# A change to a kernel

A Trainium2 kernel in Tile for eight cores. Each change is traced through the code before it is run; then its result is given, and at the end why.

## The inputs

From the reference program:

~~~python
kernel_name = 'mk_xattn_seq_d1_seqx_r8_5d478d'
_drawn_inputs = setup_float32
def setup_float32(seed: int=0):
    np.random.seed(seed)
    _w = jnp.asarray
    def _rec_inputs():
        import jax
        import jax.numpy as jnp
        _rk = jax.random.key(0)
        x = -0.0002928 + 1 * jax.random.normal(jax.random.fold_in(_rk, 1), (1, 1024, 128), jnp.float32)
        _lenS = 1024 - jax.random.randint(jax.random.fold_in(_rk, 7), (1,), 0, max(1, 1024 // 4) + 1, jnp.int32)
        _lenS2 = 6404 - jax.random.randint(jax.random.fold_in(_rk, 8), (1,), 0, max(1, 6404 // 4) + 1, jnp.int32)
        _ctx_1024P = jax.random.normal(jax.random.fold_in(_rk, 11), (1, 16, 128), jnp.float32)
        _ctx_1024c = jax.random.dirichlet(jax.random.fold_in(_rk, 511), 0.3 * jnp.ones((16,), jnp.float32), (1, 6404))
        _ctx_1024t = jnp.einsum('bsk,bkd->bsd', _ctx_1024c, _ctx_1024P)
        _ctx_1024t = _ctx_1024t * jax.lax.rsqrt(jnp.mean(jnp.square(_ctx_1024t)) + 1e-12) * 0.953939
        ctx_1024 = -1.39393e-06 + 0.999914 * (_ctx_1024t + 0.3 * jax.random.normal(jax.random.fold_in(_rk, 611), (1, 6404, 128), jnp.float32))
        return (x, ctx_1024)
    x, ctx_1024 = _rec_inputs()
    def _L0_xattn_setup():
        import jax, jax.numpy as jnp
        import numpy as np
        N_HEADS, D_MODEL, D_K, D_V = (16, 128, 64, 64)
        B, S = (2, 256)
        key = jax.random.key(0)
        k = jax.random.split(key, 7)
        s = 1.0 / np.sqrt(D_MODEL)
        return {'input_Q': jax.random.normal(k[0], (B, S, D_MODEL), jnp.float32), 'input_K': jax.random.normal(k[1], (B, S, D_MODEL), jnp.float32), 'input_V': jax.random.normal(k[2], (B, S, D_MODEL), jnp.float32), 'W_Q': jax.random.normal(k[3], (D_MODEL, N_HEADS * D_K), jnp.float32) * s, 'W_K': jax.random.normal(k[4], (D_MODEL, N_HEADS * D_K), jnp.float32) * s, 'W_V': jax.random.normal(k[5], (D_MODEL, N_HEADS * D_V), jnp.float32) * s, 'W_O': jax.random.normal(k[6], (N_HEADS * D_V, D_MODEL), jnp.float32) * s}
    _L0_xattn_all = _L0_xattn_setup()
    _L0_xattn_in = {k: v for k, v in _L0_xattn_all.items() if k in ('W_Q', 'W_K', 'W_V', 'W_O')}
    del _L0_xattn_all
    return {'x': x, 'ctx_1024': ctx_1024, 'L0_xattn_W_Q': _L0_xattn_in['W_Q'], 'L0_xattn_W_K': _L0_xattn_in['W_K'], 'L0_xattn_W_V': _L0_xattn_in['W_V'], 'L0_xattn_W_O': _L0_xattn_in['W_O']}
def setup_float32(seed=0):
    import zlib
    import numpy as np
    out = dict(_drawn_inputs(seed))
    spreads = {}
    factors = {}
    for name, (base, spread) in spreads.items():
        noise = np.random.default_rng([zlib.crc32(name.encode()), seed]).standard_normal(out[name].shape)
        drawn = base * np.exp(spread * noise) if base else spread * noise
        out[name] = jnp.asarray(drawn.astype(out[name].dtype))
    for name, factor in factors.items():
        out[name] = (out[name] * factor).astype(out[name].dtype)
    return out
def setup_inputs():
    return {k: jnp.asarray(v).astype(jnp.bfloat16) for k, v in setup_float32(0).items()}
~~~

## The kernel

This version passes the check below.

~~~python
import contextlib
import concourse.bass as bass
import concourse.tile as tile
from concourse import mybir
from concourse.masks import make_identity
BF = mybir.dt.bfloat16
F32 = mybir.dt.float32
I32 = mybir.dt.int32
AF = mybir.ActivationFunctionType
ALU = mybir.AluOpType
ET = mybir.EngineType
NQ, D, NK = 1024, 128, 6404
NT = 50
NREM = NK - NT * 128
NJ = 8
CORES = [list(range(8))]
CHUNKS = [4] * 12 + [2]
STARTS = [sum(CHUNKS[:i]) for i in range(len(CHUNKS))]
QBS = [256, 256, 256, 128, 128]
NB = len(QBS)
L0 = 10
FLAG_B = 2
SAFE_SCORE = 64.0
BOUND_LIMIT = (8.0 * SAFE_SCORE) ** 2
SPLIT_A, SPLIT_B = [42, 43, 44, 45], [46, 47, 48, 49]
QOFF = [sum(QBS[:i]) for i in range(NB)]
def input_shard_spec():
    ax = ("core_a", "core_b", "hbm")
    return {
        "L0_xattn_W_Q": (None, ax),
        "L0_xattn_W_K": (None, ax),
        "L0_xattn_W_V": (None, ax),
    }
def where(t):
    for i in range(len(CHUNKS) - 1, -1, -1):
        if t >= STARTS[i]:
            return i, t - STARTS[i]
def group_len(b):
    return 2 if b == 0 else 768 // QBS[b]
def places(b, n):
    w = QBS[b]
    if n * w < 768:
        return [[(h, a * w) for h in range(2)] for a in range(n)]
    m = 512 // w
    return [[(h, a * w) if a < m else (2, (h * (n - m) + a - m) * w) for h in range(2)] for a in range(n)]
def groups_of(b):
    n = group_len(b)
    if b == 3:
        return [list(range(g, g + 6)) for g in range(0, 42, 6)] + [list(range(42, 46)), list(range(46, 50))]
    if b == NB - 1:
        return [list(range(g, g + 6)) for g in range(0, 42, 6)] + [SPLIT_A, SPLIT_B]
    return [list(range(g, min(g + n, NT))) for g in range(0, NT, n)]
def units(b, ts):
    if ts is SPLIT_A:
        u = []
        for a in range(4):
            u += [(ts[a], 0, 0, a * 128), (ts[a], 1, 1, a * 128)]
        return u + [(t, 0, 2, a * 128) for a, t in enumerate(SPLIT_B)]
    if ts is SPLIT_B:
        return [(t, 1, 0, a * 128) for a, t in enumerate(ts)]
    return [(t, h, *pl[h]) for t, pl in zip(ts, places(b, len(ts))) for h in range(2)]
def kernel(tc: tile.TileContext, ins: dict, outs: list) -> None:
    nc = tc.nc
    x_d = ins["x"][0]
    c_d = ins["ctx_1024"][0]
    out_d = outs[0][0]
    x_v = x_d.rearrange("(j p) d -> p j d", j=NJ)
    o_v = out_d.rearrange("(j p) d -> p j d", j=NJ)
    with contextlib.ExitStack() as es:
        cp = es.enter_context(tc.sbuf_pool(name="const", bufs=1))
        wp = es.enter_context(tc.sbuf_pool(name="work", bufs=14))
        ep = es.enter_context(tc.sbuf_pool(name="ep", bufs=2))
        pa = es.enter_context(tc.psum_pool(name="pacc", bufs=1))
        first_es, rest_es = contextlib.ExitStack(), contextlib.ExitStack()
        pm0 = first_es.enter_context(tc.psum_pool(name="pm0", bufs=1))
        pp0 = first_es.enter_context(tc.psum_pool(name="ps0", bufs=2))
        pools = {}
        es.enter_context(tc.manual_schedule(engines={ET.PE, ET.Activation, ET.DVE, ET.SP}))
        ident = cp.tile([128, 128], BF, name="ident")
        wq = cp.tile([128, 128], BF, name="wq")
        wk = cp.tile([128, 128], BF, name="wk")
        wv = cp.tile([128, 128], BF, name="wv")
        wo = cp.tile([128, 8, 128], BF, name="wo")
        x_sb = cp.tile([128, NJ, 128], BF, name="x_sb")
        xT0 = cp.tile([128, 256], BF, name="xT0")
        xT1 = cp.tile([128, 768], BF, name="xT1")
        qT0 = cp.tile([128, 256], BF, name="qT0")
        qT1 = cp.tile([128, 768], BF, name="qT1")
        ctail = cp.tile([128, NREM], BF, name="ctail")
        cT_t = [cp.tile([128, n, 128], BF, name=f"cT{i}") for i, n in enumerate(CHUNKS)]
        kT_t = [cp.tile([128, n, 128], BF, name=f"kT{i}") for i, n in enumerate(CHUNKS)]
        v_t = [cp.tile([128, n, 2, 65], BF, name=f"v{i}") for i, n in enumerate(CHUNKS)]
        warm = cp.tile([128, 1], F32, name="warm")
        wsrc = cp.tile([128, 512], BF, name="wsrc")
        zk = cp.tile([128, 184], BF, name="zk")
        crep = cp.tile([128, 32, NREM], BF, name="crep")
        vrep = cp.tile([64, 2, 65], BF, name="vrep")
        vmask = cp.tile([64, 16], BF, name="vmask")
        vl = cp.tile([64, 8, 2, 65], BF, name="vl")
        pls = [cp.tile([64, 128], BF, name=f"pl{i}") for i in range(2)]
        wid = [QBS[b] + (2 if b == FLAG_B else 0) for b in range(NB)]
        rbuf = [cp.tile([128, 8, wid[b]], BF, name=f"rbuf{b}") for b in range(NB)]
        sbuf = [cp.tile([128, wid[b]], BF, name=f"sbuf{b}") for b in range(NB)]
        sbuf4b = cp.tile([128, 128], BF, name="sbuf4b")
        wo1 = cp.tile([128, 128], BF, name="wo1")
        woc = cp.tile([128, 8, 128], BF, name="woc")
        xc = cp.tile([128, 2, 128], BF, name="xc")
        eps = cp.tile([128, 1], F32, name="eps")
        qz = cp.tile([128, 2, 768], BF, name="qz")
        bo = cp.tile([128, 128], BF, name="bo")
        ones = cp.tile([128, 128], BF, name="ones")
        ksum = cp.tile([128, len(CHUNKS) * 128 + 8], BF, name="ksum")
        qsq = cp.tile([128, 1024], BF, name="qsq")
        mxs = cp.tile([128, 6], F32, name="mxs")
        bnd = cp.tile([128, 2], F32, name="bnd")
        bad = cp.tile([128, 1], I32, name="bad")
        def q_ap(b):
            return qT0[:] if b == 0 else qT1[:, QOFF[b] - 256:QOFF[b] - 256 + QBS[b]]
        nc.gpsimd.dma_start(out=wk[:], in_=ins["L0_xattn_W_K"][:, :])
        make_identity(nc, ident[:])
        nc.scalar.dma_start(out=wq[:], in_=ins["L0_xattn_W_Q"][:, :])
        nc.scalar.dma_start(out=wv[:], in_=ins["L0_xattn_W_V"][:, :])
        nc.vector.memset(wsrc[:, 0:128], 0.0)
        nc.vector.memset(warm[:], 1.0)
        nc.vector.memset(wsrc[:, 128:512], 0.0)
        for i, n in enumerate(CHUNKS):
            nc.vector.memset(v_t[i][:, :, :, 64:65], 1.0)
        nc.scalar.preload_act_table_set("natural_log_exp_and_others")
        nc.scalar.activation(warm[:], warm[:], AF.Exp)
        hp0 = pa.tile([128, 512], F32, tag="acc1", name="hp0")
        def heat(n, cols=512, hp=None):
            hp = hp0 if hp is None else hp
            for _ in range(n):
                nc.tensor.matmul(hp[:, 0:cols], wsrc[:, 0:128], wsrc[:, 0:cols], start=True, stop=True)
        heat(19, 128)
        def load_c(i):
            n, s = CHUNKS[i], STARTS[i]
            cf = cT_t[i][:].rearrange("p t k -> p (t k)")
            nc.sync.dma_start_transpose(out=cf, in_=c_d[s * 128:(s + n) * 128, :])
        nc.sync.dma_start(out=x_sb[:, 0:2, :], in_=x_v[:, 0:2, :])
        for i in range(len(CHUNKS)):
            load_c(i)
            if i == 2:
                nc.sync.dma_start(out=x_sb[:, 2:4, :], in_=x_v[:, 2:4, :])
            if i == 8:
                nc.sync.dma_start(out=x_sb[:, 4:8, :], in_=x_v[:, 4:8, :])
        nc.sync.dma_start(out=wo[:], in_=ins["L0_xattn_W_O"].rearrange("(r p) d -> p r d", p=128))
        pid = nc.sync.partition_id()
        nc.sync.dma_start(out=wo1[:], in_=ins["L0_xattn_W_O"][bass.ds(pid * 128, 128), :])
        nc.gpsimd.memset(zk[:], 0.0)
        nc.gpsimd.memset(ones[:], 1.0)
        nc.gpsimd.memset(eps[:], 1e-5)
        nc.gpsimd.memset(qz[:], 0.0)
        nc.gpsimd.dma_start(out=ctail[:], in_=c_d[NK - NREM:NK, :].rearrange("k d -> d k"))
        nc.gpsimd.memset(bo[:], 0.0)
        nc.gpsimd.memset(bo[0:64, 0:64], 1.0)
        nc.gpsimd.memset(bo[64:128, 64:128], 1.0)
        nc.gpsimd.memset(vrep[:, :, 64:65], 1.0)
        nc.gpsimd.memset(vmask[:], 1.0)
        nc.gpsimd.affine_select(out=vmask[:], in_=vmask[:], pattern=[[-4, 16]], base=0,
                                channel_multiplier=1, compare_op=ALU.is_ge, fill=0.0)
        nc.gpsimd.affine_select(out=vmask[:], in_=vmask[:], pattern=[[4, 16]], base=3,
                                channel_multiplier=-1, compare_op=ALU.is_ge, fill=0.0)
        nc.gpsimd.tensor_copy(crep[:], ctail[:].unsqueeze(1).to_broadcast([128, 32, NREM]))
        def scratch(tag, dt=F32):
            return pm0.tile([128, 512], dt, tag=tag, name="scratch" + tag)
        def spare(tag, dt=F32):
            return pa.tile([128, 512], dt, tag=tag, name="spare" + tag)
        def score_tile(b):
            if b == 0:
                return pp0.tile([128, 2, 512], F32, tag="s", name="sp0")
            return pools["s"].tile([128, 3, 512], F32, tag="s", name="sp")
        def misc(b, name, dt=F32):
            return pa.tile([128, 512], dt, tag=f"acc{b % 2}", name=name)
        def x_rest(tile, lo):
            xp = tile
            for k in range(2):
                nc.tensor.transpose(xp[:, k * 128:(k + 1) * 128], x_sb[:, 2 + lo // 128 + k, :], ident[:])
            nc.vector.tensor_copy(xT1[:, lo:lo + 256], xp[:, 0:256])
        def q_rest(t, lo, hi):
            nc.tensor.matmul(t[:, 0:hi - lo], wq[:], xT1[:, lo:hi], start=True, stop=True)
            nc.vector.tensor_copy(qT1[:, lo:hi], t[:, 0:hi - lo])
            nc.gpsimd.tensor_copy(qz[0:64, 0, lo:hi], qT1[0:64, lo:hi])
            nc.gpsimd.tensor_copy(qz[64:128, 1, lo:hi], qT1[64:128, lo:hi])
        def k_part(sp, i, lo=0, hi=None, eng="dve"):
            hi = CHUNKS[i] if hi is None else hi
            kp = sp[:, 0:(hi - lo) * 128]
            nc.tensor.matmul(kp, wk[:], cT_t[i][:, lo:hi, :].rearrange("p t k -> p (t k)"), start=True, stop=True)
            kd = kT_t[i][:, lo:hi, :].rearrange("p t k -> p (t k)")
            if eng == "act":
                nc.scalar.copy(kd, kp)
            else:
                nc.vector.tensor_copy(kd, kp)
        def v_part(sp, i, lo=0, hi=None, eng="dve"):
            hi = CHUNKS[i] if hi is None else hi
            vp = sp[:, 0:(hi - lo) * 128].rearrange("p (t h d) -> p t h d", h=2, d=64)
            for t in range(lo, hi):
                nc.tensor.matmul(vp[:, t - lo], cT_t[i][:, t, :], wv[:], start=True, stop=True)
            if eng == "act":
                nc.scalar.copy(v_t[i][:, lo:hi, :, 0:64], vp)
            else:
                nc.vector.tensor_copy(v_t[i][:, lo:hi, :, 0:64], vp)
        def k_norms(i, e):
            n = CHUNKS[i]
            kf = kT_t[i][:].rearrange("p t k -> p (t k)")
            sq = ep.tile([128, 512], BF, tag="sq" if e is nc.vector else "sqp", name="sq")
            e.tensor_tensor(sq[:, 0:n * 128], kf, kf, ALU.mult)
            if n > 2:
                e.tensor_tensor(sq[:, 0:256], sq[:, 0:256], sq[:, 256:512], ALU.add)
            e.tensor_tensor(ksum[:, i * 128:(i + 1) * 128], sq[:, 0:128], sq[:, 128:256], ALU.add)
        def rest_norms():
            o = len(CHUNKS) * 128
            nc.gpsimd.tensor_tensor(ksum[:, o:o + 8], zk[:, 56:64], zk[:, 56:64], ALU.mult)
            nc.gpsimd.tensor_tensor(qsq[:, 0:256], qT0[:], qT0[:], ALU.mult)
            nc.gpsimd.tensor_tensor(qsq[:, 256:1024], qT1[:], qT1[:], ALU.mult)
        def norm_max(k):
            if k < 4:
                src = ksum[:, k * 418:(k + 1) * 418]
            else:
                src = qsq[:, (k - 4) * 512:(k - 3) * 512]
            w = src.shape[1]
            t = misc(2, "nrm")
            nc.tensor.matmul(t[:, 0:w], bo[:], src, start=True, stop=True)
            nc.vector.reduce_max(mxs[:, k:k + 1], t[:, 0:w], axis=mybir.AxisListType.X)
        def bound_flag():
            nc.vector.reduce_max(bnd[:, 0:1], mxs[:, 0:4], axis=mybir.AxisListType.X)
            nc.vector.reduce_max(bnd[:, 1:2], mxs[:, 4:6], axis=mybir.AxisListType.X)
            nc.vector.tensor_tensor(bnd[:, 0:1], bnd[:, 0:1], bnd[:, 1:2], ALU.mult)
            nc.vector.tensor_scalar(sbuf[FLAG_B][:, 256:257], bnd[:, 0:1], BOUND_LIMIT, None, ALU.is_le)
            nc.vector.tensor_scalar(sbuf[FLAG_B][:, 257:258], bnd[:, 0:1], BOUND_LIMIT, None, ALU.is_le)
        def all_flags():
            t = misc(3, "flg")
            nc.tensor.matmul(t[:, 0:8], ones[:], rbuf[FLAG_B][:, :, 256], start=True, stop=True)
            nc.vector.reduce_sum(bnd[:, 1:2], t[:, 0:8], axis=mybir.AxisListType.X)
            nc.vector.tensor_scalar(bad[:], bnd[:, 1:2], 1023.5, None, ALU.is_lt)
        def rem_a():
            t = spare("acc0")
            tk, tv = t[:, 128:128 + NREM], t[:, 0:128]
            nc.tensor.matmul(tk, wk[:], ctail[:], start=True, stop=True)
            nc.tensor.matmul(tv, crep[:].rearrange("p c k -> p (c k)"), wv[:], start=True, stop=True)
            nc.vector.tensor_copy(zk[0:64, 56:60], tk[0:64, :])
            nc.vector.tensor_copy(zk[64:128, 60:64], tk[64:128, :])
            nc.vector.tensor_copy(vrep[:, :, 0:64], tv[0:64, :].rearrange("p (h d) -> p h d", h=2))
            nc.gpsimd.tensor_tensor(vl[:], vrep[:].unsqueeze(1).to_broadcast([64, 8, 2, 65]),
                                    vmask[:].rearrange("p (j h) -> p j h", h=2).unsqueeze(3).to_broadcast([64, 8, 2, 65]),
                                    ALU.mult)
        def rem_b(k, step=0):
            if step == 0:
                rb["t"] = (spare("acc1") if k == 0 else misc(1, "rb"))[:, 0:128]
            t = rb["t"]
            last = 1 if k == 0 else NJ - 1
            for j in (2 * step + 2 * k, 2 * step + 2 * k + 1):
                q = qT0[:, j * 128:(j + 1) * 128] if j < 2 else qT1[:, (j - 2) * 128:(j - 1) * 128]
                nc.tensor.matmul(t, zk[:, 56 - 8 * j:184 - 8 * j], q, start=(j == 2 * k), stop=(j == last))
            if j == last:
                nc.scalar.activation(pls[k][:], t[0:64, :], AF.Exp, scale=0.125)
        rb = {}
        def qk(b, ts):
            n, w = len(ts), QBS[b]
            if b and "s" not in pools:
                first_es.close()
                pools["s"] = rest_es.enter_context(tc.psum_pool(name="ps", bufs=2, reuse_waits="tile"))
            sp = score_tile(b)
            q = q_ap(b)
            if ts is SPLIT_A or ts is SPLIT_B:
                for t, h, k, c in units(b, ts):
                    i, o = where(t)
                    nc.tensor.matmul(sp[:, k, c:c + w], kT_t[i][h * 64:(h + 1) * 64, o, :],
                                     q[h * 64:(h + 1) * 64, :], start=True, stop=True)
                p = wp.tile([128, 3, 512], BF, tag="p", name="p")
                nb = 3 if ts is SPLIT_A else 1
                nc.scalar.activation(p[:, 0:nb, :], sp[:, 0:nb, :], AF.Exp, scale=0.125)
                return p
            pl_ = places(b, n)
            for a, t in enumerate(ts):
                i, o = where(t)
                if pl_[a][0][0] == 2:
                    c, d = pl_[a][0][1], pl_[a][1][1]
                    r = sp[:, 2, :].rearrange("p (h x) -> p h x", h=2)
                    nc.tensor.matmul(r[:, :, c:c + w], kT_t[i][:, o, :],
                                     qz[:, :, QOFF[b] - 256:QOFF[b] - 256 + w], start=True, stop=True)
                    continue
                for h in range(2):
                    k, c = pl_[a][h]
                    nc.tensor.matmul(sp[:, k, c:c + w],
                                     kT_t[i][h * 64:(h + 1) * 64, o, :],
                                     q[h * 64:(h + 1) * 64, :],
                                     start=True, stop=True)
            p = wp.tile([128, 3, 512], BF, tag="p", name="p")
            if n * w < 768:
                nc.scalar.activation(p[:, 0:2, 0:n * w], sp[:, 0:2, 0:n * w], AF.Exp, scale=0.125)
            else:
                nc.scalar.activation(p[:], sp[:], AF.Exp, scale=0.125)
            return p
        def av(b, acc, ts, p):
            w = QBS[b]
            nq = w // 128
            pl_ = places(b, len(ts))
            for a, t in enumerate(ts):
                i, o = where(t)
                for h in range(2):
                    k, c = pl_[a][h]
                    for qt in range(nq):
                        r = h * nq + qt
                        for half in range(len(acc)):
                            rows = slice(half * 64, half * 64 + 64) if len(acc) == 2 else slice(0, 128)
                            nc.tensor.matmul(acc[half][:, r, :],
                                             p[rows, k, c + qt * 128:c + (qt + 1) * 128],
                                             v_t[i][rows, o, h, :],
                                             start=(t == 0 and r == 0), stop=(half == 1 and t == NT - 1),
                                             skip_group_check=True)
        def av_head(h, acc, ts, p):
            b = NB - 1
            for t, hh, k, c in units(b, ts):
                if hh != h:
                    continue
                i, o = where(t)
                nc.tensor.matmul(acc[:], p[:, k, c:c + 128], v_t[i][:, o, h, :],
                                 start=(t == 0), stop=(t == NT - 1), skip_group_check=True)
                if t == 0:
                    nc.tensor.matmul(acc[:], pls[1][:], vl[:, QOFF[b] // 128, h, :],
                                     start=False, stop=False, skip_group_check=True)
        def av_rem(b, acc):
            nq = QBS[b] // 128
            for h in range(2):
                for qt in range(nq):
                    j = QOFF[b] // 128 + qt
                    nc.tensor.matmul(acc[0][:, h * nq + qt, :], pls[min(b, 1)][:], vl[:, j, h, :],
                                     start=False, stop=True, skip_group_check=True)
        st8 = [dict() for _ in range(NB)]
        def fin_a(b, acc):
            nq = QBS[b] // 128
            if len(acc) == 2:
                a0 = ep.tile([128, 2 * nq, 65], F32, tag="a0", name="a0")
                nc.vector.tensor_copy(a0[:], acc[0][:])
                tot = ep.tile([128, 2 * nq, 65], F32, tag="tot", name="tot")
                nc.vector.tensor_tensor(tot[:], a0[:], acc[1][:], ALU.add)
            else:
                tot = acc[0]
            cx = ep.tile([128, nq, 2, 64], BF, tag="cx", name="cx")
            rl = ep.tile([128, 2 * nq, 1], F32, tag="rl", name="rl")
            nc.vector.reciprocal(rl[:], tot[:, :, 64:65])
            nc.vector.tensor_tensor(cx[:].rearrange("p q h d -> p h q d"),
                                    tot[:, :, 0:64].rearrange("p (h q) d -> p h q d", h=2),
                                    rl[:].rearrange("p (h q) o -> p h q o", h=2).to_broadcast([128, 2, nq, 64]),
                                    ALU.mult)
            st8[b]["cx"] = cx
        cx4 = cp.tile([128, 2, 64], BF, name="cx4")
        def fin_head(h, acc):
            rl = ep.tile([128, 1], F32, tag="rl4", name="rl4")
            nc.vector.reciprocal(rl[:], acc[:, 64:65])
            nc.vector.tensor_tensor(cx4[:, h, :], acc[:, 0:64], rl[:].to_broadcast([128, 64]), ALU.mult)
        def send_head(h):
            b, rows = NB - 1, slice(h * 64, h * 64 + 64)
            tp = pa.tile([128, 128], BF, tag=f"acc{1 - h}", name="cxt4")
            if h == 0:
                nc.tensor.transpose(tp[0:64, :], cx4[:, 0, :], ident[:])
            else:
                nc.tensor.transpose(tp[:], cx4[:].rearrange("p h d -> p (h d)"), ident[:])
            src = sbuf[b] if h == 0 else sbuf4b
            nc.vector.tensor_copy(src[rows, :], tp[rows, :])
            cc = coll["cc"]
            inc = cc.remote_dma_broadcast_einops(rbuf[b][rows], src[rows], remote_sem=cc.sems[b + h],
                                                 repeat="R p f -> S p R f", local_sem=cc.sems[NB + 1])
            cc.wait_inc(cc.sems[b + h], inc, acquire=[rbuf[b][rows]])
            if h == 1:
                cc.wait_inc(cc.sems[NB + 1], 2 * nc.gpsimd.remote_dma_broadcast_local_sem_inc,
                            acquire_for_writing=[sbuf[b][0:64], sbuf4b[64:128]], block_collective=True)
        coll = {}
        ces = contextlib.ExitStack()
        def fin_b(b):
            nq = QBS[b] // 128
            cx = st8[b]["cx"]
            tp = pa.tile([128, nq, 128], BF, tag=f"acc{(b + 1) % 2}", name="cxt")
            for q in range(nq):
                nc.tensor.transpose(tp[:, q, :], cx[:, q].rearrange("p h d -> p (h d)"), ident[:])
            if b >= 3:
                nc.vector.tensor_copy(sbuf[b][:], tp[:].rearrange("p q d -> p (q d)"))
                send(b)
            else:
                cxT = ep.tile([128, nq, 128], BF, tag="cxT", name="cxT")
                nc.vector.tensor_copy(cxT[:], tp[:])
                st8[b]["cxT"] = cxT
        def fin_c(b):
            cxT = st8[b]["cxT"]
            op = misc(b + 1, "op")
            for q in range(2):
                nc.tensor.matmul(op[:, q * 128:(q + 1) * 128], cxT[:, q, :], wo1[:], start=True, stop=True)
            nc.vector.tensor_copy(sbuf[b][:, 0:256], op[:, 0:256])
            send(b)
        def send(b):
            if b == 0:
                nc.gpsimd.tensor_copy(rbuf[0][:, 0, 0:QBS[0]], sbuf[0][:, 0:QBS[0]])
                coll["cc"] = ces.enter_context(
                    tc.collective(replica_groups=CORES, shared_outs=[r[:] for r in rbuf], sems=NB + 2))
            cc = coll["cc"]
            inc = cc.remote_dma_broadcast_einops(rbuf[b][:], sbuf[b][:], remote_sem=cc.sems[b],
                                                 repeat="R p f -> S p R f")
            cc.wait_inc(cc.sems[b], inc, acquire=[rbuf[b][:]])
        def project(yp, rb, w, q, start=True):
            for r in range(8):
                nc.tensor.matmul(yp, rb[:, r, q * 128:(q + 1) * 128], w[:, r, :],
                                 start=(start and r == 0), stop=(r == 7))
        def center(dst, src, n):
            ms = ep.tile([128, n, 1], F32, tag="ms", name="ms")
            nc.vector.reduce_sum(ms[:, :, 0], src, axis=mybir.AxisListType.X)
            nc.vector.scalar_tensor_tensor(dst, ms[:].to_broadcast([128, n, 128]), -1.0 / 128, src,
                                           ALU.mult, ALU.add)
        def ln_x(b, yp):
            nc.tensor.matmul(yp, ident[:], xc[:, b - 3, :], start=True, stop=False)
        def ln_tail(b, yp):
            project(yp, rbuf[b], woc, 0, start=False)
            ss = ep.tile([128, 1], F32, tag="ss", name="ss")
            jk = ep.tile([128, 128], BF, tag="jk", name="jk")
            nc.scalar.activation(jk[:], yp, AF.Square, accum_out=ss[:])
            y = ep.tile([128, 1], F32, tag="yt", name="yt")
            nc.scalar.activation(y[:], ss[:], AF.Ln, scale=1.0 / 128, bias=eps[:])
            nc.scalar.activation(y[:], y[:], AF.Exp, scale=-0.5)
            o = ep.tile([128, 128], BF, tag="ot", name="ot")
            nc.scalar.activation(o[:], yp, AF.Copy, scale=y[:])
            nc.sync.dma_start(out=o_v[:, QOFF[b] // 128, :], in_=o[:])
        sums = {}
        def ln_sum(b):
            sums[b] = ep.tile([128, 2, 128], F32, tag="yps", name="yps")
            nc.vector.reduce_sum(sums[b][:].rearrange("p q d -> p (q d)"),
                                 rbuf[b][:, :, 0:256].rearrange("p r f -> p f r"), axis=mybir.AxisListType.X)
        def ln_rest(b):
            layernorm_of(sums[b], None, slice(QOFF[b] // 128, QOFF[b] // 128 + 2), 2)
        def layernorm(b):
            ln_sum(b)
            ln_rest(b)
        def layernorm_of(yp, ypp, js, nq):
            if yp is None:
                yp = ep.tile([128, nq, 128], F32, tag="yps", name="yps")
            yf = yp[:].rearrange("p q d -> p (q d)")
            if ypp is None:
                ypp = yf
            nc.vector.tensor_tensor(yf, ypp[:, 0:nq * 128],
                                    x_sb[:, js, :].rearrange("p j d -> p (j d)"), ALU.add)
            st = ep.tile([128, nq, 6], F32, tag="st", name="st")
            mv = ep.tile([128, nq, 2], F32, tag="mv", name="mv")
            for q in range(nq):
                nc.vector.bn_stats(st[:, q, :], yp[:, q, :])
            for q in range(nq):
                nc.vector.bn_aggr(mv[:, q, :], st[:, q, :])
            v = ep.tile([128, nq], F32, tag="v", name="v")
            nc.vector.tensor_scalar(v[:], mv[:, :, 1], 1e-5, None, ALU.add)
            y = ep.tile([128, nq], F32, tag="y", name="y")
            nc.vector.tensor_scalar(y[:].bitcast(I32), v[:].bitcast(I32), 1, None, ALU.arith_shift_right)
            nc.vector.tensor_scalar(y[:].bitcast(I32), y[:].bitcast(I32), -1.0, float(0x5f3759df),
                                    ALU.mult, ALU.add)
            t = ep.tile([128, nq], F32, tag="t", name="t")
            for _ in range(2):
                nc.vector.tensor_tensor(t[:], y[:], y[:], ALU.mult)
                nc.vector.scalar_tensor_tensor(t[:], t[:], -0.5, v[:], ALU.mult, ALU.mult)
                nc.vector.scalar_tensor_tensor(y[:], t[:], 1.5, y[:], ALU.add, ALU.mult)
            o = ep.tile([128, nq, 128], BF, tag="o", name="o")
            for q in range(nq):
                nc.vector.tensor_scalar(o[:, q, :], yp[:, q, :], mv[:, q, 0:1], y[:, q:q + 1],
                                        ALU.subtract, ALU.mult)
            nc.sync.dma_start(out=o_v[:, js, :], in_=o[:])
        def slow_path():
            ssend = cp.tile([128, NJ * 128], BF, name="ssend")
            srecv = cp.tile([128, 8, NJ * 128], BF, name="srecv")
            nch = len(CHUNKS)
            qall = cp.tile([128, 2, NQ], BF, name="qall")
            cxall = cp.tile([128, 2, NJ, 64], BF, name="cxall")
            vh = cp.tile([128, NT, 65], BF, name="vh")
            vhr = cp.tile([64, 65], BF, name="vhr")
            kr = cp.tile([128, NREM], BF, name="kr")
            nc.vector.memset(qall[:], 0.0)
            for h in range(2):
                hr = slice(h * 64, h * 64 + 64)
                nc.vector.tensor_copy(qall[hr, h, 0:256], qT0[hr, :])
                nc.vector.tensor_copy(qall[hr, h, 256:1024], qT1[hr, :])
            with tc.For_i(0, 2, 1) as h:
                for c in range(nch):
                    s0 = STARTS[c]
                    nc.vector.tensor_copy(vh[:, s0:s0 + CHUNKS[c], :].unsqueeze(2), v_t[c][:, :, bass.ds(h, 1), :])
                nc.vector.tensor_copy(vhr[:].unsqueeze(1), vrep[:, bass.ds(h, 1), :])
                nc.vector.tensor_copy(kr[:], zk[:, bass.ds(h * 4 + 56, NREM)])
                with tc.For_i(0, NJ, 1) as j:
                    qs = ep.tile([128, 128], BF, tag="qs", name="qs")
                    nc.vector.tensor_copy(qs[:].unsqueeze(1), qall[:, bass.ds(h, 1), bass.ds(j * 128, 128)])
                    def score(c):
                        sp = pools["s"].tile([128, 512], F32, tag="s", name="ssp")
                        if c < nch:
                            w = CHUNKS[c] * 128
                            k = kT_t[c][:].rearrange("p t k -> p (t k)")
                        else:
                            w, k = NREM, kr[:]
                        nc.tensor.matmul(sp[:, 0:w], qs[:], k, start=True, stop=True)
                        return sp, w
                    mx = ep.tile([128, nch + 1], F32, tag="smx", name="smx")
                    for c in range(nch + 1):
                        sp, w = score(c)
                        nc.vector.reduce_max(mx[:, c:c + 1], sp[:, 0:w], axis=mybir.AxisListType.X)
                    nb = ep.tile([128, 1], F32, tag="snb", name="snb")
                    nc.vector.reduce_max(nb[:], mx[:], axis=mybir.AxisListType.X)
                    nc.vector.tensor_scalar(nb[:], nb[:], -0.125, None, ALU.mult)
                    acc = pa.tile([128, 65], F32, tag="acc0", name="sacc")
                    for c in range(nch + 1):
                        sp, w = score(c)
                        p = wp.tile([128, 512], BF, tag="p", name="sp_p")
                        nc.scalar.activation(p[:, 0:w], sp[:, 0:w], AF.Exp, bias=nb[:], scale=0.125)
                        tp = pa.tile([128, 4, 128], BF, tag="acc1", name="stp")
                        pT = wp.tile([128, 4, 128], BF, tag="spT", name="spT")
                        if c < nch:
                            n = CHUNKS[c]
                            for t in range(n):
                                nc.tensor.transpose(tp[:, t, :], p[:, t * 128:(t + 1) * 128], ident[:])
                            nc.vector.tensor_copy(pT[:, 0:n, :], tp[:, 0:n, :])
                            for t in range(n):
                                nc.tensor.matmul(acc[:], pT[:, t, :], vh[:, STARTS[c] + t, :],
                                                 start=(c == 0 and t == 0), stop=False)
                        else:
                            nc.tensor.transpose(tp[0:NREM, 0, :], p[:, 0:NREM], ident[:])
                            nc.vector.tensor_copy(pT[0:NREM, 0, :], tp[0:NREM, 0, :])
                            nc.tensor.matmul(acc[:], pT[0:NREM, 0, :], vhr[0:NREM, :], start=False, stop=True)
                    rl = ep.tile([128, 1], F32, tag="srl", name="srl")
                    nc.vector.reciprocal(rl[:], acc[:, 64:65])
                    nc.vector.tensor_scalar(cxall[:, bass.ds(h, 1), bass.ds(j, 1), :],
                                            acc[:, 0:64].unsqueeze(1).unsqueeze(1), rl[:], None, ALU.mult)
            with tc.For_i(0, NJ, 1) as j:
                cx = ep.tile([128, 2, 1, 64], BF, tag="scx", name="scx")
                nc.vector.tensor_copy(cx[:], cxall[:, :, bass.ds(j, 1), :])
                tp = pa.tile([128, 128], BF, tag="acc1", name="scxt")
                nc.tensor.transpose(tp[:], cx[:].rearrange("p h o d -> p (h o d)"), ident[:])
                nc.vector.tensor_copy(ssend[:, bass.ds(j * 128, 128)], tp[:])
            with tc.collective(replica_groups=CORES, shared_outs=[srecv[:]], sems=1) as cc:
                (recv,) = cc.sems
                inc = cc.remote_dma_broadcast_einops(srecv[:], ssend[:], remote_sem=recv,
                                                     repeat="R p f -> S p R f")
                cc.wait_inc(recv, inc, acquire=[srecv[:]])
            with tc.For_i(0, NJ, 1) as j:
                rj = ep.tile([128, 8, 128], BF, tag="rj", name="rj")
                nc.vector.tensor_copy(rj[:], srecv[:, :, bass.ds(j * 128, 128)])
                yp = pa.tile([128, 128], F32, tag="acc0", name="syp")
                project(yp[:], rj, wo, 0)
                layernorm_of(None, yp, bass.ds(j, 1), 1)
        AV_STEP = {m: 0 for m in range(L0)}
        AV_STEP.update({25: 2, 26: 2, 27: 2, 28: 2, 29: 2, 46: 2, 62: 2, 70: 2})
        budget = 0
        LN_AT = {1: (0, 9), 2: (1, 12)}
        seq = [(b, ts) for b in range(NB) for ts in groups_of(b)]
        ps, accs = {}, {}
        qp0 = pa.tile([128, 512], F32, tag="acc0", name="qp0")
        st = score_tile(0)
        xp0 = scratch("k", BF)
        for j in range(2):
            nc.tensor.transpose(xp0[:, j * 128:(j + 1) * 128], x_sb[:, j, :], ident[:])
        nc.vector.tensor_copy(xT0[:], xp0[:, 0:256])
        heat(5, 128, hp0)
        sv = scratch("v")
        nc.tensor.matmul(qp0[:, 0:128], wq[:], xT0[:, 0:128], start=True, stop=True)
        nc.tensor.matmul(sv[:, 0:128], wq[:], xT0[:, 128:256], start=True, stop=True)
        nc.vector.tensor_copy(qT0[:, 0:128], qp0[:, 0:128])
        nc.scalar.copy(qT0[:, 128:256], sv[:, 0:128])
        k_part(st[:, 0, :], 0, 0, 1, eng="act")
        k_part(scratch("k"), 0, 1, 2)
        k_part(scratch("v"), 0, 2, 4)
        gi = [0] * NB
        later = []
        n_av = 0
        def step_av(n):
            b, ts = seq[n]
            first, last = ts[0] == 0, ts[-1] == NT - 1
            if b == NB - 1:
                g = gi[b]
                gi[b] += 1
                if first:
                    accs[b] = [pa.tile([128, 65], F32, tag="acc1", name="acc1"), None]
                if ts is not SPLIT_B:
                    av_head(0, accs[b][0], ts, ps[n])
                later.append((ts, ps.pop(n)))
                if ts is SPLIT_A:
                    fin_head(0, accs[b][0])
                if g == 1:
                    fin_b(b - 1)
                if g == 2:
                    ln_rest(2)
                if g >= 2 and accs[b][1] is None:
                    accs[b][1] = pa.tile([128, 65], F32, tag="acc0", name="acc0")
                for _ in range(2 if g < 6 else len(later)):
                    if g >= 2 and later:
                        av_head(1, accs[b][1], *later.pop(0))
                if last:
                    assert not later
                    fin_head(1, accs[b][1])
                return
            if first:
                nq = QBS[b] // 128
                tags = ("acc0", "acc1") if b == 0 else (f"acc{(b + 1) % 2}",)
                accs[b] = [pa.tile([128, 2 * nq, 65], F32, tag=g, name=g) for g in tags]
            av(b, accs[b], ts, ps.pop(n))
            if last and b == 0:
                av_rem(b, accs[b])
            if b:
                after_av(b, gi[b])
            if last:
                fin_a(b, accs[b])
            gi[b] += 1
        def after_av(b, gi):
                if gi == 2:
                    fin_b(b - 1)
                if gi == (13 if b == 1 else 1):
                    av_rem(b, accs[b])
                if b == 1 and gi in (5, 7):
                    x_rest(misc(1, "xp", BF), 128 * (gi - 3))
                if b == 1 and gi in (6, 8):
                    q_rest(misc(1, "qp"), 128 * (gi - 4), 128 * (gi - 2))
                if b == 1 and gi == 9:
                    rest_norms()
                if b == 1 and gi in (9, 10, 11):
                    rem_b(1, gi - 9)
                if b == 1 and 3 <= gi < 16:
                    k_norms(gi - 3, nc.vector if gi % 2 else nc.gpsimd)
                if b == 2 and 5 <= gi < 11:
                    norm_max(gi - 5)
                if b == 2 and gi == 11:
                    bound_flag()
                if b < 4 and gi == 3:
                    fin_c(b - 1)
                if b in LN_AT and gi == LN_AT[b][1]:
                    layernorm(LN_AT[b][0])
                if b == 3 and gi == 6:
                    ln_sum(2)
                if b == 3 and gi == 7:
                    all_flags()
                if b == 1 and gi == 11:
                    center(woc[:], wo[:], 8)
                if b == 3 and gi == 3:
                    center(xc[:], x_sb[:, 6:8, :], 2)
        for m, (b, ts) in enumerate(seq):
            ps[m] = qk(b, ts)
            budget += AV_STEP.get(m, 1)
            while n_av < budget:
                step_av(n_av)
                n_av += 1
            if b == 0:
                if m == 0:
                    k_part(scratch("k"), 1)
                if m == 1:
                    v_part(scratch("v"), 0)
                elif m and m % 2 == 0 and m < 24:
                    if m // 2 + 1 < len(CHUNKS):
                        k_part(scratch("k"), m // 2 + 1)
                    v_part(scratch("v"), m // 2)
                if m == 23:
                    v_part(scratch("k"), 12)
                if m in (1, 2, 3):
                    heat((4, 2, 2)[m - 1], 128, hp0)
                if m == 3:
                    x_rest(spare("acc1", BF), 0)
                if m == 5:
                    q_rest(spare("acc1"), 0, 256)
                if m == 5:
                    rem_a()
                if m == 7:
                    rem_b(0)
        while n_av < len(seq):
            step_av(n_av)
            n_av += 1
        tailt = score_tile(1)
        yps = score_tile(1)
        y3, y4 = yps[:, 0, 0:128], tailt[:, 1, 0:128]
        hp = tailt[:, 0, :]
        ln_x(3, y3)
        ln_x(4, y4)
        send_head(0)
        heat(2, 128, hp)
        send_head(1)
        heat(4, 128, hp)
        ln_tail(3, y3)
        heat(9, 128, hp)
        ln_tail(4, y4)
        ces.close()
        flag = nc.values_load(bad[0:1, 0:1], min_val=0, max_val=1)
        with tc.If(flag != 0):
            slow_path()
        rest_es.close()
~~~

## The check

Each version is built for the chip and then run in the instruction-level simulator with its race detector on. The run must end, and the outputs must be finite and agree with the reference within bounds. A version can fail by a data race, a semaphore race, a deadlock, NaN or inf, wrong values, a read of memory that it has not written, or a refusal by the build. The simulator fills memory that was never written with NaN and refuses most reads of bytes that still belong to an earlier tile. Tile gives a tile its slot at its first write; tiles of one tag take their slots in the order in which the code first writes them, while other ready work may be reordered; a deadlock over slots is found when the kernel is built. The race detector takes semaphore waits and drains, with what follows from them, as order. Queue order serves between TensorE's matmuls and transposes, except in the row-tile case below; on another engine it does not order a compute instruction's write after an earlier compute instruction's read, whatever the distance. It also counts as data races, when nothing orders them, two engines on one PSUM bank and 32-partition quadrant, reads included; two matmuls from different row tiles of one tiling mode into one bank and quadrant; and two Pool instructions in which different Q7 cores both read or both write the same 16 partitions, the cores being counted from each operand's start partition. A wait on an engine's compute instruction covers its earlier compute instructions. Most reads of SBUF or PSUM bytes last written under another tensor's name are refused, padding included.

## Change 1, to the kernel above

~~~diff
--- before.py
+++ after.py
@@ -99,8 +99,10 @@
         vl = cp.tile([64, 8, 2, 65], BF, name="vl")
         pls = [cp.tile([64, 128], BF, name=f"pl{i}") for i in range(2)]
         wid = [QBS[b] + (2 if b == FLAG_B else 0) for b in range(NB)]
-        rbuf = [cp.tile([128, 8, wid[b]], BF, name=f"rbuf{b}") for b in range(NB)]
+        rbuf = [cp.tile([128, 8, wid[b]], BF, name=f"rbuf{b}") for b in range(NB - 1)]
         sbuf = [cp.tile([128, wid[b]], BF, name=f"sbuf{b}") for b in range(NB)]
+        rb4 = [cp.tile([128, 4, 128], BF, name=f"rb4{h}") for h in range(2)]
+        woh = [cp.tile([128, 4, 128], BF, name=f"woh{h}") for h in range(2)]
         sbuf4b = cp.tile([128, 128], BF, name="sbuf4b")
         wo1 = cp.tile([128, 128], BF, name="wo1")
         woc = cp.tile([128, 8, 128], BF, name="woc")
@@ -145,6 +147,9 @@
             if i == 8:
                 nc.sync.dma_start(out=x_sb[:, 4:8, :], in_=x_v[:, 4:8, :])
         nc.sync.dma_start(out=wo[:], in_=ins["L0_xattn_W_O"].rearrange("(r p) d -> p r d", p=128))
+        for h in range(2):
+            nc.sync.dma_start(out=woh[h][:].rearrange("q a d -> q (a d)"),
+                              in_=ins["L0_xattn_W_O"].rearrange("(r h p a) d -> h r p (a d)", h=2, p=16, a=4)[h])
         pid = nc.sync.partition_id()
         nc.sync.dma_start(out=wo1[:], in_=ins["L0_xattn_W_O"][bass.ds(pid * 128, 128), :])
         nc.gpsimd.memset(zk[:], 0.0)
@@ -360,9 +365,10 @@
             src = sbuf[b] if h == 0 else sbuf4b
             nc.vector.tensor_copy(src[rows, :], tp[rows, :])
             cc = coll["cc"]
-            inc = cc.remote_dma_broadcast_einops(rbuf[b][rows], src[rows], remote_sem=cc.sems[b + h],
-                                                 repeat="R p f -> S p R f", local_sem=cc.sems[NB + 1])
-            cc.wait_inc(cc.sems[b + h], inc, acquire=[rbuf[b][rows]])
+            inc = cc.remote_dma_broadcast_einops(rb4[h][:], src[rows], remote_sem=cc.sems[b + h],
+                                                 repeat="R (p a) f -> S (R p) a f", sizes={"a": 4},
+                                                 local_sem=cc.sems[NB + 1])
+            cc.wait_inc(cc.sems[b + h], inc, acquire=[rb4[h][:]])
             if h == 1:
                 cc.wait_inc(cc.sems[NB + 1], 2 * nc.gpsimd.remote_dma_broadcast_local_sem_inc,
                             acquire_for_writing=[sbuf[b][0:64], sbuf4b[64:128]], block_collective=True)
@@ -392,15 +398,19 @@
             if b == 0:
                 nc.gpsimd.tensor_copy(rbuf[0][:, 0, 0:QBS[0]], sbuf[0][:, 0:QBS[0]])
                 coll["cc"] = ces.enter_context(
-                    tc.collective(replica_groups=CORES, shared_outs=[r[:] for r in rbuf], sems=NB + 2))
+                    tc.collective(replica_groups=CORES, shared_outs=[r[:] for r in rbuf + rb4], sems=NB + 2))
             cc = coll["cc"]
             inc = cc.remote_dma_broadcast_einops(rbuf[b][:], sbuf[b][:], remote_sem=cc.sems[b],
                                                  repeat="R p f -> S p R f")
             cc.wait_inc(cc.sems[b], inc, acquire=[rbuf[b][:]])
-        def project(yp, rb, w, q, start=True):
-            for r in range(8):
+        def project(yp, rb, w, q, start=True, lo=0, hi=8):
+            for r in range(lo, hi):
                 nc.tensor.matmul(yp, rb[:, r, q * 128:(q + 1) * 128], w[:, r, :],
                                  start=(start and r == 0), stop=(r == 7))
+        def project_heads(yp):
+            for h in range(2):
+                for a in range(4):
+                    nc.tensor.matmul(yp, rb4[h][:, a, :], woh[h][:, a, :], start=False, stop=(h == 1 and a == 3))
         def center(dst, src, n):
             ms = ep.tile([128, n, 1], F32, tag="ms", name="ms")
             nc.vector.reduce_sum(ms[:, :, 0], src, axis=mybir.AxisListType.X)
@@ -409,7 +419,6 @@
         def ln_x(b, yp):
             nc.tensor.matmul(yp, ident[:], xc[:, b - 3, :], start=True, stop=False)
         def ln_tail(b, yp):
-            project(yp, rbuf[b], woc, 0, start=False)
             ss = ep.tile([128, 1], F32, tag="ss", name="ss")
             jk = ep.tile([128, 128], BF, tag="jk", name="jk")
             nc.scalar.activation(jk[:], yp, AF.Square, accum_out=ss[:])
@@ -623,6 +632,8 @@
                     fin_c(b - 1)
                 if b in LN_AT and gi == LN_AT[b][1]:
                     layernorm(LN_AT[b][0])
+                if b == 2 and gi in (2, 3):
+                    center(woh[gi - 2][:], woh[gi - 2][:], 4)
                 if b == 3 and gi == 6:
                     ln_sum(2)
                 if b == 3 and gi == 7:
@@ -666,13 +677,14 @@
         y3, y4 = yps[:, 0, 0:128], tailt[:, 1, 0:128]
         hp = tailt[:, 0, :]
         ln_x(3, y3)
+        project(y3, rbuf[3], woc, 0, start=False, hi=4)
+        send_head(0)
+        project(y3, rbuf[3], woc, 0, start=False, lo=4)
+        ln_tail(3, y3)
+        send_head(1)
         ln_x(4, y4)
-        send_head(0)
-        heat(2, 128, hp)
-        send_head(1)
-        heat(4, 128, hp)
-        ln_tail(3, y3)
-        heat(9, 128, hp)
+        heat(14, 128, hp)
+        project_heads(y4)
         ln_tail(4, y4)
         ces.close()
         flag = nc.values_load(bad[0:1, 0:1], min_val=0, max_val=1)
~~~

### Trace

1. The diff, in order.
   - Tiles: `rbuf` shrinks to four entries. Two `rb4` tiles [128,4,128] and two `woh` tiles [128,4,128] are new, all bf16 in `cp`.
   - Loads: two SP DMAs fill `woh[h]` from W_O before the `wo1` load.
   - `send_head`: the destination becomes `rb4[h]` with the pattern `R (p a) f -> S (R p) a f`, a=4. Semaphores stay `cc.sems[4]`, `[5]` and `[6]`.
   - `send`: `shared_outs` becomes `rbuf + rb4`.
   - `project` gains lo/hi, `project_heads` is new, and `ln_tail` loses its `project`.
   - `after_av`: at b=2, gi 2 and 3, `woh` is centred in place.
   - Tail: the order of ln, projection, sends and heat changes.

2. Is any `rbuf[4]` left? The uses are `send(b)`, called with b=0..2 from `fin_c` and b=3 from `fin_b`; `all_flags` with index 2; `ln_sum` with 0, 1, 2; and `project(y3, rbuf[3], ...)`. `send_head` had the index 4 and now names `rb4[h]`. The old `ln_tail` line that read `rbuf[b]` is removed. No stale index remains.

3. Space. Replacing `rbuf[4]` (2048 bytes per partition) by two 1024-byte tiles is neutral. `woh` adds 2 x 1024 = 2 KiB. A rough sum, slow path included, gives about 114 KiB for `cp`, 14 x 4 KiB = 56 KiB for `wp` and about 20 KiB for `ep`: near 192 KiB against roughly 208 usable. That is more than 5 KiB of margin.

4. Do data and weight rows agree? Core r sends head h as 64 rows, row = 4p + a with p in 0..15. The destination is partition q = 16r + p, free index a. First: r=0, p=0, a=0 lands on q=0. Middle: r=3, row 21 gives p=5, a=1, q=53. Last: r=7, row 63 gives q=127, a=3. The weight pattern `(r h p a) d -> h r p (a d)` has W_O row 128r + 64h + 4p + a, iterated r then p, so position q = 16r + p holds a=0..3. For r=3, h=1, row 21 it is W_O row 469 at q=53, a=1, as needed. W_O is absent from `input_shard_spec`, so all 1024 rows are present and r resolves to 8.

5. Is the `woh` DMA legal? The output view is [128, 512]; the input after `[h]` is [8, 16, 512], strides 16384, 512, 1 elements. r and p cannot merge, since 16 x 512 = 8192 is not 16384. Both sides have 65,536 elements in the same order, and each run is 512 contiguous elements. The SBUF side keeps partitions in dim 0, which the Trainium skill requires of SBUF-side DMA patterns (a later dim must not step partitions). Whether the builder balances a rank-2 against a rank-3 view is not shown by a printed line. It stays as a residual risk.

6. The broadcast pattern raises the same question. The source `src[rows]` is 64 partitions by 128; the destination per sender is 16 partitions by 4 x 128 contiguous elements. If lowered with p and a as separate source dims, a would step partitions; if (p a) stays one dim of 64, it is sound. The helper's lowering is left out. It accepts a composed axis with `sizes`, and the returned `inc` feeds `wait_inc`, so no hand-computed count goes stale.

7. Every byte of `rb4[h]`: eight senders x 16 partitions = 128 partitions, all four a, including a core's own share, as R covers all cores in the old pattern too. The wait `cc.wait_inc(cc.sems[b + h], inc, acquire=[rb4[h][:]])` precedes `project_heads` in code, so the reader is ordered under the same name. No local write touches `rb4`, and both tiles are in `shared_outs`. Nothing is read unwritten.

8. Semaphores: NB + 2 = 7, indices 0..6. Index 4 is head 0, 5 is head 1, 6 is local for both heads with `2 * ...local_sem_inc`. b=0..3 use 0..3. Each remote semaphore serves one message, so no mixed increments arise.

9. In-place centring: `center(woh[0][:], woh[0][:], 4)` sums d into fp32 `ms` [128,4,1], then `scalar_tensor_tensor` reads `ms` broadcast and src, writing src at identical addresses. The rule against overlap concerns partial overlap; this op has two tensor inputs and exactly equal addresses. The DVE read-after-write on `ms` gets Tile's semaphore. Block b=2 has 17 groups (50 tiles by 3), so gi 2 and 3 occur, once each. The `woh` DMA wait is Tile's too. Subtracting each row's mean over d matches what `woc` holds, so y4 remains centred.

10. PSUM in the tail. Slots hold three banks: `y3` is yps bank 0, `y4` tailt bank 1, `hp` tailt bank 0. `ln_x(3)` opens with start=True; r=0..3 and then r=4..7 add with start=False, stop at r=7. Between them the head-0 transpose goes to the `acc1` bank, elsewhere, so `has_written` bits of y3's bank are not cleared. `ln_x(4)` opens y4; 14 heats clear only bank 0; the eight `project_heads` matmuls add in bank 1. Sums come out complete.

11. Collisions: ACT reads y3 in `ln_tail(3)` while PE does the head-1 transpose (`acc0`), `ln_x(4)` and heats. All are different banks. DVE copies from `acc1` and `acc0` tiles are waited on through their data. The `acc1` slot was read last by `fin_head(0)`, `acc0` by `fin_head(1)`, both issued earlier. No bank is shared.

12. Does the moved projection deadlock? PE now waits for `rbuf[3]` from all cores before the head-0 transpose. Each core's `send(3)` is issued at g==1 of the last block and depends on no head-0 message. With every core past `send(3)`, the wait is met; head 0 then goes out, then the remaining y3 work, then head 1. `project_heads` waits only after both sends are issued. ACT's `ln_tail(3)` needs only PE's y3 and precedes no producer of head 1. No cycle.

13. Source reuse: `sbuf[4]` and `sbuf4b` are written once per send; the local wait with `block_collective=True` is kept. The added DVE centring only delays `after_av` work. The delayed `wo1` load is still covered by Tile's wait before `fin_c(0)`.

14. Weighing: mapping, sums, banks and waits close. The riskiest access is the broadcast into `rb4[h]`, closed by `acquire=[rb4[h][:]]` and by `woh` having the same row order. What remains is builder refusal of the unequal view ranks in step 5 or of the split pattern in step 6; neither is shown to be refused. The forecast is a pass, with H as the runner-up.

Verdict before the run: it passes the check (chance of passing: 70 in 100).

### Result

The version passed the check.

## Why change 1 passed

A near version read memory that it had not written, or went out of bounds:

~~~text
concourse.bass_interp.WorkerFailure: Worker process crashed during simulation: 1 (exit code 1), 2 (exit code 1), 3 (exit code 1), 4 (exit code 1), 5 (exit code 1), 6 (exit code 1), 7 (exit code 1), 8 (exit code 1)
Worker 1 raised ValueError: woh0_184: access pattern [[8192, 8], [1, 8192]] at element offset 0, with 2-byte elements, spans bytes [0, 16384) of each partition, counted from the tensor's first byte there, but the tensor's bytes there are [0, 1024). On trn2 a run past the end does not wrap into the next partition: it lands on whatever is allocated after the tensor in the same one. Keep the access inside the tensor, or allocate one tensor that covers the whole range
[cut]
~~~

From that version to this one:

~~~diff
--- before.py
+++ after.py
@@ -149,5 +149,5 @@
         nc.sync.dma_start(out=wo[:], in_=ins["L0_xattn_W_O"].rearrange("(r p) d -> p r d", p=128))
         for h in range(2):
-            nc.sync.dma_start(out=woh[h][:].rearrange("(r p) a d -> r p (a d)", p=16),
+            nc.sync.dma_start(out=woh[h][:].rearrange("q a d -> q (a d)"),
                               in_=ins["L0_xattn_W_O"].rearrange("(r h p a) d -> h r p (a d)", h=2, p=16, a=4)[h])
         pid = nc.sync.partition_id()
~~~

The riskiest place is the `woh` load. W_O rows `(r h p a)` must land at partition q = 16r + p, the layout that the broadcast `R (p a) f -> S (R p) a f` gives `rb4[h]`. The passing line keeps the SBUF side as `woh[h][:].rearrange("q a d -> q (a d)")`: dim 0 walks all 128 partitions, and each row holds 4 x 128 = 512 elements, 1024 bytes. The r and p split stays on the DRAM side.

The near version split the SBUF side instead, with `"(r p) a d -> r p (a d)", p=16`. Its p step of 512 elements equals the run length, so p and (a d) merge into the message's `[[8192, 8], [1, 8192]]`. That makes 8192 x 2 = 16384 bytes in one partition against the tensor's 1024. The deciding rule comes from the skill page on DMA (partitions come from dim 0 only, and later dims run inside that row) and from the message; they agree.

The matching data reach `project_heads` through `acquire=[rb4[h][:]]`: `wait_inc` only declares the count, and the later read of that buffer waits for it. Behaviour on a chip: not run.

The trace in hindsight. The forecast was right. Step 5 decided it: it kept partitions in dim 0 and recounted 65,536 elements on both sides. Steps 4 and 7 closed the row order and the acquired read. Steps 5 and 6 rested on left-out builder lines, namely the rank-2 against rank-3 views and the lowering of the split broadcast; the pass settles that the build and the simulator accept both. The space figures in step 3 hold on recount: about 114 KiB in `cp`, 56 KiB in `wp` and about 20 KiB in `ep`.

To carry over. When a DMA reshapes rows into an SBUF tile, check that the SBUF view leaves all partitions in dim 0 and that each row's run fits the tile's bytes per partition. In a load from DRAM such as `woh`'s, put the split of the row index on the DRAM side or use separate DMAs, then check that matching operands share one row order.
